# A change to a kernel

A Trainium2 kernel in Tile. Each change is traced through the code before it is run; then its result is given, and at the end why.

## The inputs

From the reference program:

~~~python
kernel_name = 'mk_conv_seq_d1_conv_nchw384_a830e4'
def setup_inputs(seed: int = 0):
    np.random.seed(seed)
    _w = jnp.asarray
    def _rec_inputs():
        import jax
        import jax.numpy as jnp
        _gk = jax.random.key(seed)
        x = -0.0005058 + 1 * jax.random.normal(jax.random.fold_in(_gk, 1), (4, 384, 48, 48), jnp.float32)
        return x
    x = _rec_inputs()
    def _L0_conv_setup():
        import jax, jax.numpy as jnp
        import numpy as np
        from jax import lax
        DIM = 384
        NUM_HEADS = 8
        HEAD_DIM = DIM // NUM_HEADS
        KS = 7
        LN_EPS = 1e-06
        BN_EPS = 1e-05
        def _layernorm(t, g, b):
            mu = jnp.mean(t, axis=-1, keepdims=True)
            var = jnp.mean(jnp.square(t - mu), axis=-1, keepdims=True)
            return (t - mu) * lax.rsqrt(var + LN_EPS) * g + b
        key = jax.random.key(seed)
        ks = jax.random.split(key, 8)
        B, C, H, W = (4, DIM, 48, 48)
        x = jax.random.normal(ks[0], (B, C, H, W), dtype=jnp.float32)
        conv_w = jax.random.normal(ks[1], (C, 1, KS, KS), dtype=jnp.float32) * (1.0 / KS)
        bn_gamma = jnp.ones((C,), jnp.float32)
        bn_beta = jnp.zeros((C,), jnp.float32)
        bn_mean = jnp.zeros((C,), jnp.float32)
        bn_var = jnp.ones((C,), jnp.float32)
        ln_gamma = jnp.ones((C,), jnp.float32)
        ln_beta = jnp.zeros((C,), jnp.float32)
        qkv_w = jax.random.normal(ks[2], (3 * C, C), dtype=jnp.float32) * C ** (-0.5)
        qkv_b = jnp.zeros((3 * C,), jnp.float32)
        proj_w = jax.random.normal(ks[3], (C, C), dtype=jnp.float32) * C ** (-0.5)
        proj_b = jnp.zeros((C,), jnp.float32)
        return dict(x=x, conv_w=conv_w, bn_gamma=bn_gamma, bn_beta=bn_beta, bn_mean=bn_mean, bn_var=bn_var, ln_gamma=ln_gamma, ln_beta=ln_beta, qkv_w=qkv_w, qkv_b=qkv_b, proj_w=proj_w, proj_b=proj_b)
    _L0_conv_all = _L0_conv_setup()
    _L0_conv_in = {k: v for k, v in _L0_conv_all.items() if k in ('conv_w', 'bn_gamma', 'bn_beta', 'bn_mean', 'bn_var', 'ln_gamma', 'ln_beta', 'qkv_w', 'qkv_b', 'proj_w', 'proj_b', )}
    del _L0_conv_all
    return {
        "x": x,
        "L0_conv_conv_w": _L0_conv_in["conv_w"],
        "L0_conv_bn_gamma": _L0_conv_in["bn_gamma"],
        "L0_conv_bn_beta": _L0_conv_in["bn_beta"],
        "L0_conv_bn_mean": _L0_conv_in["bn_mean"],
        "L0_conv_bn_var": _L0_conv_in["bn_var"],
        "L0_conv_ln_gamma": _L0_conv_in["ln_gamma"],
        "L0_conv_ln_beta": _L0_conv_in["ln_beta"],
        "L0_conv_qkv_w": _L0_conv_in["qkv_w"],
        "L0_conv_qkv_b": _L0_conv_in["qkv_b"],
        "L0_conv_proj_w": _L0_conv_in["proj_w"],
        "L0_conv_proj_b": _L0_conv_in["proj_b"],
    }
~~~

## The kernel

This version passes the check below. Parts that the changes do not touch are left out, as marked.

~~~python
# ... lines 1 to 12 stand in the diff
P = 128
NH = 8
HD = 48
KS = 7
LN_EPS = 1e-6
BN_EPS = 1e-5
SAFE = 1e15
RG = 8
BATCH = 6
NSLOT = 12
# ... lines 23 to 29 stand in the diff
    heads = a[0:288].rearrange("(c h d) f -> h d c f", c=3, h=2)
    tails = a[288:384].rearrange("(h c r) f -> h r c f", h=2, c=3)
    return [(0, heads[0]), (48, tails[0]), (64, heads[1]), (112, tails[1])]
@with_exitstack
def unshifted_pass(
    ctx: ExitStack,
    tc: tile.TileContext,
    x: bass.AP,
    conv_w: bass.AP,
    bn: bass.AP,
    ln: bass.AP,
    ln_pair: bass.AP,
    qk_b: bass.AP,
    v_b: bass.AP,
    qkv_wT: bass.AP,
    proj_wT: bass.AP,
    proj_b: bass.AP,
    out: bass.AP,
    inside: bass.AP,
    judge,
):
    nc = tc.nc
    B, C, N = x.shape
    W = 48
    H = N // W
    CC = C // P
    G = RG * W
    NG = N // G
    NB = G // P
    NP = NH // 2
    KB = N // P
    SCALE = float(HD) ** -0.5
    HA = HD + 1
    NT = B * NG
    PAD = KS // 2
    const = ctx.enter_context(tc.tile_pool(name="const", bufs=1))
# ... lines 66 to 82 stand in the diff
        for p0, piece in segments(src):
            queue.dma_start(out=dst[p0 : p0 + piece.shape[0]], in_=piece)
    xn = {}
    def place_x(b, g):
        xn[b, g] = big.tile([P, CC, G], F32, tag=f"xn{g}", name=f"xn{b}_{g}")
# ... lines 88 to 91 left out
    def load_slab(b, g, parts=1):
        first, end = max(0, g * RG - PAD), min(H, (g + 1) * RG + PAD)
        t = work.tile([P, CC, (RG + 2 * PAD) * W], F32, tag="slab", name=f"slab{b}_{g}")
        edges = (first, (g + 1) * RG, end) if parts == 2 else (first, end)
        for a, e in zip(edges, edges[1:]):
            load_packed(t[:, :, (a - first) * W : (e - first) * W], x[b, :, a * W : e * W])
        slabs[b, g] = (t, first, end)
    loads = ExitStack()
    loads.enter_context(
        tc.manual_schedule(engines={mybir.EngineType.SP, mybir.EngineType.Pool})
    )
    nc.scalar.preload_act_table_set("natural_log_exp_and_others")
    T0 = KS * KS
    natural = const.tile([P, CC, T0 + 1], F32, tag="natural", name="natural")
    norms = const.tile([P, 4, CC], F32, tag="norms", name="norms")
    vec = const.tile([P, CC, T0 + 1], F32, tag="vec", name="vec")
    cw, shift = vec[:, :, 0:T0], vec[:, :, T0]
    of_ln = const.tile([P, 2, CC], F32, tag="of_ln", name="of_ln")
    gain, beta = of_ln[:, 0], of_ln[:, 1]
    inv = const.tile([P, CC], F32, tag="inv", name="inv")
    neg_half = const.tile([P, CC], F32, tag="neg_half", name="neg_half")
    qk_vec = const.tile([P, 2, CC], F32, tag="qk_vec", name="qk_vec")
    vbp = const.tile([P, CC, 1], F32, tag="vbp", name="vbp")
    pb = const.tile([P, CC], F32, tag="pb", name="pb")
    ident = const.tile([P, P], F32, tag="ident", name="ident")
    mean_w = const.tile([P, P], F32, tag="mean_w", name="mean_w")
    eps = const.tile([P, 1], F32, tag="eps", name="eps")
    nc.gpsimd.memset(neg_half, -0.5)
    make_identity(nc, ident)
    nc.gpsimd.memset(mean_w, 1.0 / C)
    nc.gpsimd.memset(eps, LN_EPS)
# ... lines 123 to 129 stand in the diff
            for j, queue in enumerate(queues):
                r = 64 * j
                queue.dma_start(out=dst[r : r + HD], in_=src[j, :, :, 0:CC])
                for c in range(CC):
                    queue.dma_start(
                        out=dst[r + HD : r + 64, :, c], in_=src[j, 16 * c : 16 * c + 16, :, CC]
# ... lines 136 to 142 left out
    for c in range(CC):
        for r, n, first in ((0, HD, 0), (64, HD, 1), (48, 16, 6), (112, 16, 7)):
            head = first + 2 * c if first < 6 else first
            ch = head * HD + (16 * c if first >= 6 else 0)
            while n:
                part = min(n, P - ch % P)
# ... lines 149 to 155 stand in the diff
            packing[:, pairs.index((c, cc)), r : r + n], ident[:, r0 : r0 + n]
        )
    nc.vector.tensor_mul(inv, inv, norms[:, 0])
    nc.vector.tensor_mul(natural[:, :, T0], norms[:, 2], inv)
    nc.vector.tensor_sub(natural[:, :, T0], norms[:, 1], natural[:, :, T0])
    for c in range(CC):
        nc.vector.tensor_scalar(
            natural[:, c, 0:T0], taps_in[:, c], inv[:, c : c + 1], None, ALU.mult
        )
    def pack():
        m = two_banks()[:, 0, 0 : CC * (T0 + 1)].rearrange("p (c v) -> p c v", c=CC)
        for c in range(CC):
            mine = [pair for pair in pairs if pair[0] == c]
            for pair in mine:
                nc.tensor.matmul(
                    m[:, c, :],
                    lhsT=packing[:, pairs.index(pair), :],
                    rhs=natural[:, pair[1], :],
                    start=pair == mine[0],
                    stop=pair == mine[-1],
                )
        nc.scalar.copy(vec, m)
    w_qk = const.tile([P, CC, 2, CC, P], F32, tag="w_qk", name="w_qk")
    w_v = const.tile([P, CC, C], F32, tag="w_v", name="w_v")
    w_o = const.tile([P, CC, C], F32, tag="w_o", name="w_o")
# ... lines 181 to 189 stand in the diff
    for g in range(1, NG):
        load_x(0, g)
    load_by_pair(qk_vec, qk_b, (nc.gpsimd, nc.gpsimd))
    with nc.allow_non_contiguous_dma(reason="a few vectors, once"):
# ... lines 194 to 199 left out
    def window(slab, a, g, first, end, c, tap):
# ... lines 201 to 205 left out
        img = slab[:, c, : (end - first) * W].rearrange("p (h w) -> p h w", w=W)
        a = a.rearrange("p (h w) -> p h w", w=W)
        return (
            img[:, r0 + dy - first : r1 + dy - first, c0 + dx : c1 + dx],
            a[:, r0 - g * RG : r1 - g * RG, c0:c1],
        )
    def conv_ops(t):
        b, g = divmod(t, NG)
# ... lines 214 to 220 stand in the diff
        order = [(tap, c) for tap in taps for c in range(CC)]
        if t == 0:
            mine = [(tap, 0) for tap in taps[PE_TAPS:]]
            order = [o for o in order if o[1]] + mine
        for tap, c in order:
            part = window(slab, acc[:, c, :], g, first, end, c, tap)
            if not part:
                continue
            src, dst = part
            weight = cw[:, c, tap : tap + 1]
            if tap == taps[0]:
                nc.vector.tensor_scalar(
                    dst, src, weight, shift[:, c : c + 1], ALU.mult, ALU.add
                )
            else:
                nc.vector.scalar_tensor_tensor(dst, src, weight, dst, ALU.mult, ALU.add)
# ... lines 237 to 242 left out
    def first_products():
        first_sum = two_banks()[:, 0, :G]
        slab, first, end = slabs[0, 0]
        for i, tap in enumerate(taps[:PE_TAPS]):
            src, part = window(slab, first_sum, 0, first, end, 0, tap)
            nc.tensor.matmul(
                part, lhsT=diagonal(i), rhs=src, start=i == 0, stop=i == PE_TAPS - 1
            )
        return first_sum
    def norm_slots(t):
        return (6, 9) if t else (8, 10)
# ... lines 254 to 260 stand in the diff
            )
        if g:
            time -= {(2, 0): 0.7, (4, 1): 1.4}.get((s, half), 0.0)
        if t == 0:
            time -= {(7, 1): 1.1, (8, 1): 1.4, (9, 1): 1.1, (11, 0): 5.0}.get((s, half), 0.0)
        elif t + 1 < NT:
            time -= {(5, 1): 2.3, (6, 1): 2.2, (7, 1): 2.3, (9, 0): 0.4, (10, 0): 4.5}.get(
                (s, half), 0.0
            )
        return max(0.3, time)
# ... lines 271 to 277 stand in the diff
            time -= {1: 0.4, 3: 2.6}.get(h, 0.0)
        return time - {(1, 1): 2.7, (2, 1): 1.4}.get((g, h), 0.0)
    points, room = [], []
    for t in range(NT):
# ... lines 282 to 291 left out
    def plan(done):
        done = float(done)
        given = round(done)
        for i, point in enumerate(points):
            ahead = [(sum(room[i:end]), n - done) for end, n in due if end > i]
            rate = max((n / time for time, n in ahead[: 2 * NG]), default=0.0)
# ... lines 298 to 300 left out
    def convolve(*point):
        for _ in range(share[point]):
            next(stream)
# ... lines 304 to 306 left out
    class Norm:
        def __init__(self, src):
            self.src = src
            self.buf = work.tile([P, CC, G], F32, tag="sq", name="sq")
        def squares(self, at=slice(0, G)):
            nc.scalar.activation(self.buf[:, :, at], self.src[:, :, at], AF.Square)
        def square_jobs(self):
            for c in range(CC):
                yield lambda c=c: nc.scalar.activation(
                    self.buf[:, c, :], self.src[:, c, :], AF.Square
                )
        def add(self, src):
            nc.vector.tensor_add(self.buf[:, 0, :], src[:, 0, :], src[:, 1, :])
            nc.vector.tensor_add(self.buf[:, 0, :], self.buf[:, 0, :], src[:, 2, :])
        def sum(self):
            self.add(self.src)
        def sum_squares(self):
            self.add(self.buf)
        def mean(self, m=None):
# ... lines 326 to 332 stand in the diff
        def mean_of(self, src, at):
            self.m = two_banks()[:, 0, :G]
            project(self.m[:, at], lambda c: mean_w, lambda c: src[:, c, at])
        def centre(self, raw=None, at=slice(0, G)):
            raw = self.src if raw is None else raw
            nc.vector.tensor_sub(
                self.src[:, :, at], raw[:, :, at], over_chunks(self.m[:, at])
            )
        def root(self, at=slice(0, G)):
            y, u = self.buf[:, 1, at], self.buf[:, 2, at]
            nc.scalar.activation(u, self.m[:, at], AF.Ln, bias=eps)
            nc.scalar.activation(y, u, AF.Exp, scale=-0.5)
            nc.scalar.activation(u, y, AF.Square, scale=0.5**0.5)
        def newton(self, at=slice(0, G)):
            y, u = self.buf[:, 1, at], self.buf[:, 2, at]
            nc.vector.scalar_tensor_tensor(u, self.m[:, at], eps, u, ALU.add, ALU.mult)
            nc.vector.scalar_tensor_tensor(y, u, -1.5, y, ALU.add, ALU.mult)
            return over_chunks(y)
        def out(self):
            part = work.tile([P, few], F32, tag="part", name="part")
            parts = dram.tile([32, 4, few], F32, tag="parts", name="parts")
            self.four = work.tile([P, 4 * few], F32, tag="four", name="four")
            nc.vector.transpose(self.buf[:, 1, :], self.buf[:, 0, :])
            nc.vector.tensor_reduce(
                part, self.buf[:, 1, :].rearrange("p (k i) -> p k i", i=32), AX.X, ALU.add
            )
            nc.sync.dma_start(out=parts.rearrange("i q k -> q i k"), in_=part)
# ... lines 360 to 365 left out
        def few_in(self):
            self.v = work.tile([P, few], F32, tag="few", name="few")
            nc.vector.tensor_reduce(
                self.v, self.four.rearrange("p (q k) -> p k q", k=few), AX.X, ALU.add
            )
        def few_centre(self):
# ... lines 372 to 374 left out
            nc.vector.scalar_tensor_tensor(
                self.src, over_chunks(m), -1.0 / C, self.src, ALU.mult, ALU.add
            )
        def few_variance(self):
            self.few_in()
            nc.vector.tensor_scalar(self.v, self.v, 1.0 / C, LN_EPS, ALU.mult, ALU.add)
        def few_root(self):
            self.y = work.tile([P, few], F32, tag="few_y", name="few_y")
            self.u = work.tile([P, few], F32, tag="few_u", name="few_u")
# ... lines 384 to 386 left out
        def few_newton(self):
            u, y = self.u, self.y
            nc.vector.tensor_mul(u, u, self.v)
            nc.vector.scalar_tensor_tensor(y, u, -1.5, y, ALU.add, ALU.mult)
            nc.vector.transpose(self.buf[:, 2, :], spread(y))
            return over_chunks(self.buf[:, 2, :])
        def scale(self, rs, at=slice(0, G)):
            part = self.src[:, :, at]
            nc.vector.scalar_tensor_tensor(part, part, -1.0, rs, ALU.mult, ALU.mult)
    def project(dst, weights, src, n=G):
# ... lines 397 to 415 stand in the diff
        def value(blk, r):
            project(
                r[:, :C],
                lambda c: src[:, c, blk * P : (blk + 1) * P],
                lambda c: w_v[:, c, :],
            )
            yield
            nc.scalar.copy(v[:, blk, :, 0:HD], r[:, :C].rearrange("p (h d) -> p h d", d=HD))
            yield
# ... lines 425 to 435 stand in the diff
            queries_of_group.append(r)
            yield
            if u == CC - 1:
                for i, q in enumerate(queries_of_group):
                    nc.scalar.activation(
                        src[:, i, :], q[:, :G], AF.Identity, bias=qkb[:, 0, i : i + 1]
                    )
            yield
        def output(co, r):
            project(r[:, :G], lambda c: w_o[:, c, co * P : (co + 1) * P], lambda c: ao[:, c, :])
# ... lines 446 to 450 left out
        if ao is not None:
            todo += [(output, i) for i in range(CC)]
        while todo:
            r = two_banks()
            steps = [f(i, r[:, j, :]) for j, (f, i) in enumerate(todo[:2])]
            todo = todo[2:]
            for _ in range(2):
                for step in steps:
                    next(step)
                yield
    def both(making):
        next(making)
        next(making)
    qkb = const.tile([P, 2, CC], F32, tag="qkb", name="qkb")
    row = work.tile([P, CC, G], F32, tag="rb", name="row", bufs=1)[:, 0]
    rows = {}
    def of_row(i):
        return slice(32 * i, 32 * i + 1)
    def shift_rows():
        r = two_banks()
        for c in range(CC):
            for i in range(3):
                nc.tensor.matmul(
                    r[of_row(i), 0, :C],
                    lhsT=beta[:, c : c + 1],
                    rhs=staged[i][:, c, :],
# ... lines 477 to 479 left out
        rows.update((i, r[of_row(i), 0, :C]) for i in range(3))
    def rows_out():
        for i in (1, 2, 0):
            dst = row[of_row(i)].rearrange("o (u h d) -> o u h d", u=CC, h=2)
            nc.scalar.copy(
                dst[:, :, :, 0:HD], rows[i][:, 0:288].rearrange("o (u h d) -> o u h d", h=2, d=HD)
            )
            nc.scalar.copy(
                dst[:, :, :, HD:64],
                rows[i][:, 288:384].rearrange("o (h u r) -> o u h r", h=2, r=16),
            )
    def columns():
        r, r2 = two_banks(), two_banks()
# ... lines 493 to 503 left out
    def scale_values(*chunks):
        for c in chunks:
            nc.scalar.mul(w_v[:, c], staged[2][:, c], gain[:, c : c + 1])
    def scale_rows(i, c):
        heads = staged[i][:, c, 0:288].rearrange("p (u h d) -> p u h d", h=2, d=HD)
        tails = staged[i][:, c, 288:384].rearrange("p (h u r) -> p h u r", h=2, r=16)
# ... lines 510 to 513 left out
    def key_bias(m):
        nc.vector.tensor_add(qkb[:, 1, :], qk_vec[:, 1, :], m[1])
        nc.vector.tensor_add(vbp[:, :, 0], vbp[:, :, 0], m[2])
    def query_bias(m):
# ... lines 518 to 524 stand in the diff
                lambda c: w_o[:, c, co * P : (co + 1) * P],
                lambda c: vbp[:, c, :],
            )
        added = const.tile([P, CC], F32, tag="inv", name="added")
        nc.scalar.copy(added, m)
        return added
    queries = {}
    def local_end(t, rs):
        acc = accs[t]
        nc.vector.scalar_tensor_tensor(acc, acc, -1.0, rs, ALU.mult, ALU.mult)
    def query_end(t):
        acc = accs.pop(t)
        q = xn[divmod(t, NG)]
        q3 = work.tile([P, G], F32, tag="qt", name=f"qt{t}")
        queries[t] = q, q3
        for c in range(CC):
            nc.vector.scalar_tensor_tensor(
# ... lines 542 to 553 stand in the diff
            den = dram.tile([NH, G], F32, tag="den", name=f"den{t}")
            outputs[t] = ao, ao3, den
# ... lines 556 to 568 stand in the diff
        if p == NP - 1:
            for c in range(CC):
                for r in (0, 64):
                    nc.sync.dma_start(
                        out=ao[r + HD : r + 64, c, :], in_=ao3[r + 16 * c : r + 16 * c + 16]
                    )
    def divide(t):
        few = NH * G // P
        rd = work.tile([P, few], F32, tag="rd", name="rd")
        rb = work.tile([P, CC, G], F32, tag="rb", name="rb", bufs=1)
        rden = dram.tile([NH, G], F32, tag="rden", name=f"rden{t}")
# ... lines 580 to 585 left out
        for j in range(2):
            r = 64 * j
            last = rden[6 + j : 7 + j].rearrange("o (x n) -> o x n", x=1)
            nc.sync.dma_start(
                out=rb[r : r + HD], in_=heads[j : j + 1].to_broadcast([HD, CC, G])
            )
# ... lines 592 to 598 stand in the diff
            out=xr, in_=x[b, :, g * G : (g + 1) * G].rearrange("(c p) n -> p c n", p=P)
        )
        residuals[t] = xr
    held = {}
    def hold(t):
        held[t] = dram.tile([P, CC, G], F32, tag=f"held{t % NG}", name=f"held{t}", bufs=1)
# ... lines 605 to 611 stand in the diff
        return ao
    def finish(t, co, m, queue=nc.sync):
        b, g = divmod(t, NG)
        xr = residuals[t]
        nc.vector.scalar_tensor_tensor(
            xr[:, co, :], m, pb[:, co : co + 1], xr[:, co, :], ALU.add, ALU.add
        )
        queue.dma_start(
            out=out[b, co * P : (co + 1) * P, g * G : (g + 1) * G], in_=xr[:, co, :]
        )
# ... lines 622 to 678 stand in the diff
        nonlocal n_first
        n_first += n
        for _ in range(n):
            next(stream)
    def add_products():
        a = accs[0][:, 0, :]
        nc.vector.scalar_tensor_tensor(a, first_sum, shift[:, 0:1], a, ALU.add, ALU.add)
    def warm(n):
        m = two_banks()[:, 0, 0:P]
        for _ in range(n):
            nc.tensor.matmul(m, lhsT=mean_w, rhs=ident, start=True, stop=True)
    warm(WARM)
    blocks = [slice(i * P, (i + 1) * P) for i in range(NB)]
    raw = slabs[0, 0][0]
    norm = Norm(xn[0, 0])
    for at in blocks:
        norm.mean_of(raw, at)
        norm.centre(raw, at)
        norm.squares(at)
    for i, at in enumerate(blocks):
        norm.mean_of(norm.buf, at)
        norm.root(at)
        norm.scale(norm.newton(at), at)
# ... lines 702 to 712 left out
    next(making)
# ... lines 714 to 724 left out
    next(making)
# ... lines 726 to 730 left out
    norm.sum_squares()
    norm.mean()
    norm.root()
    both(making)
# ... lines 735 to 740 stand in the diff
        making = from_x(0, g)
        both(making)
        assert not last or n_first >= each - PE_TAPS
        norm = Norm(accs[0] if last else xn[0, g + 1])
# ... lines 745 to 761 left out
        convolve_first(6 if last else 10)
        if last:
            local_end(0, norm.newton())
# ... lines 765 to 781 stand in the diff
                before = t - NG + gk
                load_residual(before)
                making = from_x(b, gk, before, ao if gk < NG - 1 else outputs[before][0])
                new = NG - later(b) + gk if gk < later(b) else None
                old = norms_x.get(gk - 1)
                both(making)
                convolve("kv", t, gk, 0)
                if new is not None:
                    norms_x[gk] = Norm(xn[b, new])
                    norms_x[gk].sum()
                    norms_x[gk].out()
# ... lines 793 to 796 left out
                if gk == 1:
                    query_end(t)
                    rb = divide(t - 1)
                if gk == 2:
                    last_ao = outputs[t - 1][0]
                    nc.vector.tensor_mul(last_ao, last_ao, rb)
                convolve("kv", t, gk, 1)
                both(making)
                convolve("kv", t, gk, 2)
                if new is not None:
                    norms_x[gk].few_centre()
                    norms_x[gk].squares()
                both(making)
                convolve("kv", t, gk, 3)
                if old:
                    old.scale(old.few_newton())
                both(making)
                convolve("kv", t, gk, 4)
                if new is not None:
# ... lines 816 to 821 stand in the diff
        next_image = b + 1 < B
# ... lines 823 to 831 stand in the diff
                load_x(b + 1, g - later(b + 1))
            if s == NSLOT - 4 and g == NG - 1:
                if next_image:
                    ao = fetch(t - g)
# ... lines 836 to 842 stand in the diff
                        aos.append(fetch(t - g + i) if i < g else outputs[t][0])
            if coming and s == X_SLOTS[1] + 1:
                norm_x.scale(norm_x.few_newton())
            if following and s == second + 1:
# ... lines 847 to 852 stand in the diff
                jobs.extend(norm.square_jobs())
            if coming and s == X_SLOTS[1]:
                norm_x.few_variance()
# ... lines 856 to 873 stand in the diff
                norm.few_centre()
            if s == OUT_SLOT and g:
                ao = outputs[t - 1][0]
                nc.vector.tensor_mul(ao, ao, rb)
# ... lines 878 to 885 left out
            if following and s == first - 1:
                norm = Norm(accs[t + 1])
                norm.sum()
                if t:
                    norm.out()
            if following and s == first + 1:
# ... lines 892 to 900 stand in the diff
            judge[1](two_banks()[:, 0, :])
        r, r2 = two_banks(), two_banks()
        parts = r[:, 0, :G], r[:, 1, :G], r2[:, 0, :G]
        for co, m in enumerate(parts):
            project(m, lambda c: w_o[:, c, co * P : (co + 1) * P], lambda c: ao[:, c, :])
        for co, m in enumerate(parts):
# ... lines 907 to 917 left out
def conv_attention(tc: tile.TileContext, *args):
    nc = tc.nc
    few = NH * RG * 48 // P
    with tc.tile_pool(name="keep", bufs=1) as keep:
# ... lines 922 to 931 left out
        def count(m):
            counts.append(m[0:1, :few])
            nc.tensor.matmul(counts[0], lhsT=ones, rhs=outside, start=True, stop=True)
        def decide():
            nc.vector.tensor_reduce(total, counts[0], AX.X, ALU.add)
# ... lines 937 to 943 left out
def shifted_pass(
    ctx: ExitStack,
    tc: tile.TileContext,
    x: bass.AP,
    conv_w: bass.AP,
    bn: bass.AP,
    ln: bass.AP,
    ln_pair: bass.AP,
    qk_b: bass.AP,
    v_b: bass.AP,
    qkv_wT: bass.AP,
    proj_wT: bass.AP,
    proj_b: bass.AP,
    out: bass.AP,
):
    nc = tc.nc
    B, C, N = x.shape
    W = 48
    H = N // W
    CC = C // P
    G = RG * W
    NG = N // G
    NB = G // P
    NP = NH // 2
    KB = N // P
    SCALE = float(HD) ** -0.5
    HA = HD + 1
    KP = 64 + HA
    const = ctx.enter_context(tc.tile_pool(name="const", bufs=1))
    work = ctx.enter_context(tc.tile_pool(name="work", bufs=2))
    kv = ctx.enter_context(tc.tile_pool(name="kv", bufs=NG + 1))
    ps_s = ctx.enter_context(tc.tile_pool(name="ps_s", bufs=2, space=bass.MemoryType.PSUM))
    ps_o = ctx.enter_context(tc.tile_pool(name="ps_o", bufs=1, space=bass.MemoryType.PSUM))
    ps_m = ctx.enter_context(tc.tile_pool(name="ps_m", bufs=3, space=bass.MemoryType.PSUM))
# ... lines 978 to 980 left out
    def load_x(b):
        t = const.tile([P, CC, N], F32, tag="x", name=f"x{b}")
# ... lines 983 to 986 left out
    ident = const.tile([P, P], F32, tag="ident", name="ident")
    make_identity(nc, ident)
    neg_half = const.tile([P, NB], F32, tag="neg_half", name="neg_half")
    nc.gpsimd.memset(neg_half, -0.5)
    def load(name, src, shape):
        t = const.tile(shape, F32, tag=name, name=name)
        nc.scalar.dma_start(out=t, in_=src)
# ... lines 994 to 998 left out
    vb = load("vb", v_b.to_broadcast([P, C]), [P, C])
    ln_p = const.tile([P, 2, NP], F32, tag="ln_p", name="ln_p")
    qkb = const.tile([P, 2, NP], F32, tag="qkb", name="qkb")
    nc.gpsimd.memset(ln_p, 0.0)
    nc.gpsimd.memset(qkb, 0.0)
    ones = const.tile([1, NP], F32, tag="ones", name="ones")
    nc.gpsimd.memset(ones, 1.0)
    for j in range(2):
        r = 64 * j
        nc.scalar.dma_start(out=ln_p[r : r + HD], in_=ln_pair[j])
        nc.scalar.dma_start(out=qkb[r : r + HD], in_=qk_b[j])
        nc.scalar.dma_start(out=qkb[r + HD : r + HA, 1, :], in_=ones)
    nc.vector.tensor_add(qkb[:, 0, :], qkb[:, 0, :], ln_p[:, 1, :])
    w_qk = const.tile([P, CC, 2, NH, 64], F32, tag="w_qk", name="w_qk")
    w_v = const.tile([P, CC, C], F32, tag="w_v", name="w_v")
    w_o = const.tile([P, CC, C], F32, tag="w_o", name="w_o")
    nc.gpsimd.memset(w_qk, 0.0)
    for c in range(CC):
        rows = qkv_wT[c * P : (c + 1) * P, :]
        for i in (1, 0):
            nc.scalar.dma_start(
                out=w_qk[:, c, i, :, 0:HD],
                in_=rows[:, i * C : (i + 1) * C].rearrange("p (h d) -> p h d", d=HD),
            )
        nc.scalar.dma_start(out=w_v[:, c, :], in_=rows[:, 2 * C :])
        nc.scalar.dma_start(out=w_o[:, c, :], in_=proj_wT[c * P : (c + 1) * P, :])
    inv = const.tile([P, CC], F32, tag="inv", name="inv")
    shift = const.tile([P, CC], F32, tag="shift", name="shift")
# ... lines 1027 to 1033 left out
    def normalized(src, dst):
        xt = work.tile([P, NB, C], F32, tag="xt", name="xt")
# ... lines 1036 to 1038 left out
        for blk in range(NB):
# ... lines 1040 to 1044 left out
        for blk in range(NB):
# ... lines 1046 to 1052 left out
        for blk in range(NB):
# ... lines 1054 to 1062 left out
    def x_normalized(b, g):
        xs = x_tiles[b]
        kept = {}
        def dst(xt, blk):
# ... lines 1067 to 1072 left out
        for c in range(CC):
# ... lines 1074 to 1078 left out
            nc.scalar.activation(
# ... lines 1080 to 1082 left out
                bias=ln_sb[:, 1, c : c + 1],
# ... lines 1084 to 1087 left out
    def pair_projection(xnT, which, p, dst):
        ps = psum()
# ... lines 1090 to 1098 left out
    keys, values = {}, {}
    def kv_part(b, g):
# ... lines 1101 to 1107 left out
        for blk in range(NB):
            ps = psum()
# ... lines 1110 to 1123 left out
        keys[b, g], values[b, g] = k, v
    taps = sorted(range(KS * KS), key=lambda t: t != KS * KS // 2)
    queries, residuals = {}, {}
    def q_part(b, g):
        xs = x_tiles[b]
        xr = work.tile([P, CC, G], F32, tag="xr", name=f"xr{b}_{g}")
        nc.gpsimd.tensor_copy(xr, xs[:, :, g * G : (g + 1) * G])
        residuals[b, g] = xr
        acc = work.tile([P, CC, G], F32, tag="acc", name="acc", bufs=1)
        for c in range(CC):
            img = xs[:, c, :].rearrange("p (h w) -> p h w", w=W)
            a = acc[:, c, :].rearrange("p (h w) -> p h w", w=W)
            for t in taps:
# ... lines 1137 to 1141 left out
                src = img[:, r0 + dy : r1 + dy, c0 + dx : c1 + dx]
                dst = a[:, r0 - g * RG : r1 - g * RG, c0:c1]
# ... lines 1144 to 1159 left out
        qs = []
# ... lines 1161 to 1176 left out
        queries[b, g] = qs
    def max_part(b, g, p):
        q = queries[b, g][p]
        part = work.tile([P, 2 * NB, NG], F32, tag="part", name="part")
        for blk in range(NB):
# ... lines 1182 to 1196 left out
        nc.vector.tensor_reduce(neg, part, AX.X, ALU.max, negate=True)
# ... lines 1198 to 1209 left out
    def pair_output(b, g, p, osb):
        if p == 0:
            outputs[b, g] = work.tile([P, NB, NH, HD], F32, tag="ao", name="ao", bufs=1)
        ao = outputs[b, g]
        tp = psum()
        ot = tp[:, :G].rearrange("p (t h d) -> p t h d", t=NB, h=2)
        for blk in range(NB):
# ... lines 1217 to 1229 left out
    def group_output(b, g):
        ao = outputs.pop((b, g))
        xr = residuals.pop((b, g))
# ... lines 1233 to 1243 left out
        for co in range(CC):
            ps = psum()
# ... lines 1246 to 1262 left out
        for _ in range(n):
# ... lines 1264 to 1274 left out
    def attention(b, g, p, ahead, units):
# ... lines 1276 to 1279 left out
        def weigh(kb, pt):
            for j in range(2):
                r = 64 * j
                nc.tensor.matmul(
                    o[r : r + HA, :G],
                    lhsT=values[b, kb // NB][:, kb % NB, 2 * p + j, :],
                    rhs=pt[:, j, :],
                    start=kb == 0,
                    stop=kb == KB - 1,
                )
        last = None
        for kb in range(KB):
            s = ps_s.tile([P, 2, 512], F32, tag="s", name="s")
            blk = kb % NB
# ... lines 1294 to 1302 left out
            pt = work.tile([P, 2, G], F32, tag="pt", name="pt", bufs=3)
# ... lines 1304 to 1324 left out
        for _ in max_part(b, 0, 0):
# ... lines 1326 to 1348 left out
def kernel(**inputs):
# ... lines 1350 to 1353 left out
    B, C, H, W = x.shape
# ... lines 1355 to 1376 left out
    for name, a in laid.items():
        a = np.ascontiguousarray(a)
        arrays[f"in_{name}_dram"] = a
        args.append(
            nc.dram_tensor(
# ... lines 1382 to 1384 left out
    args.append(nc.dram_tensor("out_0_dram", (B, C, H * W), F32, kind="ExternalOutput").ap())
# ... lines 1386 to 1389 left out
~~~

## The check

Each version is built for the chip and then run in the instruction-level simulator with its race detector on. The run must end, and the outputs must be finite and agree with the reference within bounds. A version can fail by a data race, a semaphore race, a deadlock, NaN or inf, wrong values, a read of memory that it has not written, or a refusal by the build. The simulator fills memory that was never written with NaN and refuses most reads of bytes that still belong to an earlier tile. Tile gives a tile its slot at its first write; tiles of one tag take their slots in the order in which the code first writes them, while other ready work may be reordered; a deadlock over slots is found when the kernel is built. The race detector takes semaphore waits and drains, with what follows from them, as order. Queue order serves between TensorE's matmuls and transposes, except in the row-tile case below; on another engine it does not order a compute instruction's write after an earlier compute instruction's read, whatever the distance. It also counts as data races, when nothing orders them, two engines on one PSUM bank and 32-partition quadrant, reads included; two matmuls from different row tiles of one tiling mode into one bank and quadrant; and two Pool instructions in which different Q7 cores both read or both write the same 16 partitions, the cores being counted from each operand's start partition. A wait on an engine's compute instruction covers its earlier compute instructions. Most reads of SBUF or PSUM bytes last written under another tensor's name are refused, padding included.

## Change 1, to the kernel above

~~~diff
--- before.py
+++ after.py
@@ -1,12 +1,13 @@
 from collections import deque
 from contextlib import ExitStack
-from itertools import chain, cycle
+from itertools import chain
 import concourse.bass as bass
 import concourse.tile as tile
 from concourse import mybir
 from concourse.masks import make_identity
 from concourse._compat import with_exitstack
 F32 = mybir.dt.float32
+HALF = mybir.dt.float32r
 AF = mybir.ActivationFunctionType
 ALU = mybir.AluOpType
 AX = mybir.AxisListType
@@ -23,7 +24,6 @@
 X_SLOTS = 4, 7
 X_LATER = 3
 OUT_SLOT = 4
-LAG = 2
 WARM = 14
 PE_TAPS = 10
 def segments(a: bass.AP):
@@ -66,17 +66,11 @@
     big = ctx.enter_context(tc.tile_pool(name="big", bufs=1))
     work = ctx.enter_context(tc.tile_pool(name="work", bufs=2))
     dram = ctx.enter_context(tc.tile_pool(name="dram", bufs=2, space=bass.MemoryType.DRAM))
-    ps_r = ctx.enter_context(tc.tile_pool(name="ps_r", bufs=2, space=bass.MemoryType.PSUM))
-    ps_o = ctx.enter_context(tc.tile_pool(name="ps_o", bufs=2, space=bass.MemoryType.PSUM))
+    ps = ctx.enter_context(tc.tile_pool(name="ps", bufs=4, space=bass.MemoryType.PSUM))
     engines = {mybir.EngineType.PE, mybir.EngineType.DVE, mybir.EngineType.Activation}
     ctx.enter_context(tc.manual_schedule(engines=engines))
-    def ring():
-        return ps_r.tile([P, 2, 512], F32, tag="r", name="r")
-    def accumulator():
-        return ps_o.tile([P, 2, 512], F32, tag="o", name="o")
-    either = cycle((accumulator, ring))
-    def two_banks():
-        return next(either)()
+    def two_banks(name="r"):
+        return ps.tile([P, 2, 512], F32, tag="r", name=name)
     def over_chunks(a):
         return a.rearrange("p (o g) -> p o g", o=1).to_broadcast([P, CC, a.shape[-1]])
     def load_packed(dst, src, queue=nc.sync):
@@ -123,7 +117,20 @@
     one = const.tile([P, 1], F32, tag="one", name="one")
     nc.gpsimd.memset(one, 1.0)
     nc.sync.dma_start(out=norms, in_=bn)
-    taps_in = big.tile([P, CC, T0], F32, tag="kt0", name="taps_in")
+    start_up = big.tile([P, 2, N], F32, tag="ks", name="start_up", bufs=2).rearrange("p a n -> p (a n)")
+    taken = 0
+    def piece(*shape):
+        nonlocal taken
+        size = 1
+        for n in shape:
+            size *= n
+        part = start_up[:, taken : taken + size]
+        taken += size
+        names = "abc"[: len(shape)]
+        return part.rearrange(
+            f"p ({' '.join(names)}) -> p {' '.join(names)}", **dict(zip(names, shape))
+        )
+    taps_in = piece(CC, T0)
     nc.scalar.dma_start(out=taps_in, in_=conv_w)
     def load_by_pair(dst, src, queues):
         with nc.allow_non_contiguous_dma(reason="a few vectors, once"):
@@ -149,7 +156,7 @@
                 pieces.append((c, r, ch // P, ch % P, part))
                 r, n, ch = r + part, n - part, ch + part
     pairs = sorted({(c, cc) for c, _, cc, _, _ in pieces})
-    packing = big.tile([P, len(pairs), P], F32, tag="k1", name="packing")
+    packing = piece(len(pairs), P)
     nc.vector.memset(packing, 0.0)
     for c, r, cc, r0, n in pieces:
         nc.vector.tensor_copy(
@@ -181,9 +188,7 @@
     diagonals = [
         work.tile([P, 2, C], F32, tag="pt", name="pt", bufs=5) for _ in range(-(-PE_TAPS // 6))
     ]
-    staged = [
-        big.tile([P, CC, C], F32, tag=f"k{NG - 1 - i}", name=f"staged{i}") for i in range(3)
-    ]
+    staged = [piece(CC, C) for _ in range(3)]
     load_packed(staged[2], qkv_wT[:, 2 * C :])
     load_packed(staged[1], qkv_wT[:, C : 2 * C])
     load_packed(staged[0], qkv_wT[:, 0:C])
@@ -214,7 +219,7 @@
         if t + 1 < NT:
             load_slab(*divmod(t + 1, NG))
         slab, first, end = slabs[b, g]
-        acc = work.tile([P, CC, G], F32, tag="acc", name=f"acc{t}", bufs=3)
+        acc = work.tile([P, CC, G], F32, tag="acc", name=f"acc{t}")
         accs[t] = acc
         if t == 0:
             nc.vector.memset(acc[:, 0, :], 0.0)
@@ -254,7 +259,7 @@
     def spare(t, s, half):
         b, g = divmod(t, NG)
         first, second = norm_slots(t)
-        time = 3.8 - (0.7 if s % 3 == 0 and half else 0.0)
+        time = 3.6 - (0.0 if half else 0.6) - (0.6 if half and s % 3 == 1 else 0.0)
         if b + 1 < B and g >= later(b + 1):
             time -= {(3, 1): 2.3, (4, 1): 2.2, (5, 1): 2.3, (7, 0): 0.4, (8, 0): 2.6}.get(
                 (s, half), 0.0
@@ -271,7 +276,7 @@
     def later(b):
         return X_LATER + (b == 1)
     def spare_at_keys(b, g, h):
-        time = 4.6 - {0: 0.6, 4: 1.2}.get(h, 0.0)
+        time = 4.6 - {0: 0.6, 1: 0.7, 2: 1.4, 4: 1.2}.get(h, 0.0)
         if g < later(b):
             time -= {0: 2.3, 2: 2.2, 4: 2.3}.get(h, 0.0)
         if 0 < g <= later(b):
@@ -326,7 +331,7 @@
             self.m = two_banks()[:, 0, :G] if m is None else m
             nc.tensor.matmul(self.m, lhsT=mean_w, rhs=self.buf[:, 0, :], start=True, stop=True)
         def mean_kept(self):
-            m = ring()[:, 0, :G]
+            m = two_banks()[:, 0, :G]
             nc.tensor.matmul(m, lhsT=mean_w, rhs=self.buf[:, 0, :], start=True, stop=True)
             self.m = self.buf[:, 0, :]
             nc.scalar.copy(self.m, m)
@@ -397,19 +402,43 @@
         for c in range(CC):
             nc.tensor.matmul(dst, lhsT=weights(c), rhs=src(c), start=c == 0, stop=c == CC - 1)
     def gather_tails(dst, src):
-        for c in range(CC):
+        for i, c in enumerate((*range(CC), 0)):
             for r in (0, 64):
                 nc.sync.dma_start(
-                    out=dst[r + 16 * c : r + 16 * c + 16], in_=src[r + HD : r + 64, c, :]
+                    out=dst[r + 16 * i : r + 16 * i + 16], in_=src[r + HD : r + 64, c, :]
                 )
     keys, values = {}, {}
+    def keys_out(b, g, u, k):
+        at = slice(g * G, (g + 1) * G)
+        for j in range(2):
+            r = 64 * j
+            for head, rows, n in (
+                (2 * u + j, slice(0, HD), (r, r + HD)),
+                (6 + j, slice(16 * u, 16 * u + 16), (r + HD, r + 64)),
+            ):
+                nc.sync.dma_start(
+                    out=keys[b][head, rows, :, at], in_=k[n[0] : n[1]].bitcast(F32)
+                )
+    stacks = {}
+    def stack_keys(b, p, at=slice(0, N)):
+        if at.start == 0:
+            stacks[b, p] = big.tile([P, 2, N], HALF, tag="ks", name=f"ks{b}_{p}", bufs=2)
+        dst = stacks[b, p].bitcast(F32)
+        for j in range(2):
+            r, head = 64 * j, keys[b][2 * p + j]
+            nc.sync.dma_start(out=dst[r : r + HD, 0, at], in_=head[:, 0, at])
+            nc.sync.dma_start(out=dst[r + HD : r + 64, 0, at], in_=head[0:16, 1, at])
+            for i in range(2):
+                nc.sync.dma_start(
+                    out=dst[r + 32 * i : r + 32 * i + 32, 1, at], in_=head[16:HD, 1, at]
+                )
     def from_x(b, g, before=None, ao=None):
         src = xn[b, g]
-        k = big.tile([P, CC, G], F32, tag=f"k{g}", name=f"k{b}_{g}")
-        k3 = big.tile([P, G], F32, tag=f"kt{g}", name=f"kt{b}_{g}")
         flat = big.tile([P, NB * NH * HA + 64 - HA], F32, tag=f"v{g}", name=f"v{b}_{g}")
         v = flat[:, 0 : NB * NH * HA].rearrange("p (t h d) -> p t h d", t=NB, h=NH)
-        keys[b, g], values[b, g] = (k, k3), flat
+        values[b, g] = flat
+        if g == 0:
+            keys[b] = dram.tile([NH, HD, 2, N], F32, tag="keys", name=f"keys{b}")
         nc.gpsimd.memset(v[:, :, :, HD:HA], 1.0)
         nc.gpsimd.memset(flat[:, NB * NH * HA :], 0.0)
         queries_of_group = []
@@ -425,11 +454,13 @@
         def key(u, r):
             project(r[:, :G], lambda c: w_qk[:, c, 1, u, :], lambda c: src[:, c, :])
             yield
-            nc.scalar.activation(
-                k[:, u, :], r[:, :G], AF.Identity, bias=qkb[:, 1, u : u + 1]
-            )
-            if u == CC - 1:
-                gather_tails(k3, k)
+            bias = qkb[:, 1, u : u + 1]
+            k = work.tile([P, 2, G], HALF, tag="pt", name=f"k{b}_{g}_{u}", bufs=5)
+            nc.scalar.activation(k[:, 0, :], r[:, :G], AF.Identity, bias=bias)
+            nc.vector.scalar_tensor_tensor(
+                k[:, 1, :], r[:, :G], bias, k[:, 0, :], ALU.add, ALU.subtract
+            )
+            keys_out(b, g, u, k)
             yield
         def query(u, r):
             project(r[:, :G], lambda c: w_qk[:, c, 0, u, :], lambda c: src[:, c, :])
@@ -518,7 +549,7 @@
         nc.vector.tensor_add(qkb[:, 0, :], qk_vec[:, 0, :], m[0])
         nc.vector.tensor_add(qkb[:, 0, :], qkb[:, 0, :], beta)
     def output_bias():
-        m = ring()[:, 0, 0:CC]
+        m = two_banks()[:, 0, 0:CC]
         for co in range(CC):
             project(
                 m[:, co : co + 1],
@@ -542,12 +573,38 @@
                 q[:, c, :], acc[:, c, :], gain[:, c : c + 1], q[:, c, :], ALU.mult, ALU.add
             )
         gather_tails(q3, q)
+    stacked = {}
+    def query_of(t, p):
+        q, q3 = queries[t]
+        return q[:, p, :] if p < CC else q3
+    def high_queries(t, p):
+        qs = work.tile([P, 3, G], HALF, tag="qs", name=f"qs{t}_{p}", bufs=5)
+        stacked[t, p] = qs
+        nc.scalar.copy(qs[:, 0, :], query_of(t, p))
+    def low_queries(t, p):
+        qs = stacked[t, p]
+        nc.vector.tensor_sub(qs[:, 1, :], query_of(t, p), qs[:, 0, :])
+        qs = qs.bitcast(F32)
+        for j in range(2):
+            r = 64 * j
+            if p < CC:
+                nc.sync.dma_start(out=qs[r + HD : r + 64, 0:2], in_=qs[r : r + 16, 0:2])
+            for i in range(2):
+                nc.sync.dma_start(
+                    out=qs[r + 32 * i : r + 32 * i + 32, 2], in_=qs[r + 16 : r + HD, i]
+                )
     outputs = {}
     ended = []
-    def pair_out():
+    parts_of = deque()
+    def sums_out():
         if not ended:
             return
-        t, p, sums = ended[0]
+        t, p, i, sums = ended.pop()
+        if i:
+            part = work.tile([P, G], F32, tag="part_o", name=f"o{t}_{p}_{i}")
+            nc.scalar.copy(part[0 : 64 + HA], sums[0 : 64 + HA, 0, :G])
+            parts_of.append((t, p, i, part))
+            return
         if p == 0:
             ao = work.tile([P, CC, G], F32, tag="ao", name=f"ao{t}")
             ao3 = work.tile([P, G], F32, tag="aot", name=f"aot{t}", bufs=1)
@@ -556,13 +613,15 @@
         ao, ao3, den = outputs[t]
         dst = ao[:, p, :] if p < CC else ao3
         nc.scalar.copy(dst[0 : 64 + HA], sums[0 : 64 + HA, 0, :G])
-    def pair_add():
-        if not ended:
+    def sums_add():
+        if not parts_of:
             return
-        t, p, sums = ended.pop()
+        t, p, i, part = parts_of.popleft()
         ao, ao3, den = outputs[t]
         dst = (ao[:, p, :] if p < CC else ao3)[0 : 64 + HA]
-        nc.vector.tensor_add(dst, sums[0 : 64 + HA, 1, :G], dst)
+        nc.vector.tensor_add(dst, dst, part[0 : 64 + HA])
+        if i < KB // BATCH - 1:
+            return
         for j in range(2):
             r = 64 * j
             nc.sync.dma_start(out=den[2 * p + j : 2 * p + j + 1], in_=dst[r + HD : r + HA])
@@ -592,7 +651,7 @@
             nc.sync.dma_start(out=rb[r + HD : r + 64], in_=last.to_broadcast([16, CC, G]))
         return rb
     residuals = {}
-    def load_residual(t, tag="xr", bufs=2):
+    def load_residual(t, tag="qs", bufs=5):
         b, g = divmod(t, NG)
         xr = work.tile([P, CC, G], F32, tag=tag, name=f"xr{t}", bufs=bufs)
         nc.sync.dma_start(
@@ -605,7 +664,7 @@
         nc.sync.dma_start(out=held[t], in_=outputs[t][0])
     def fetch(t):
         if t < NT - NG:
-            ao = work.tile([P, CC, G], F32, tag="af", name=f"af{t}")
+            ao = work.tile([P, CC, G], F32, tag="qs", name=f"af{t}", bufs=5)
         else:
             ao = big.tile([P, CC, G], F32, tag=f"xn{t % NG}", name=f"af{t}")
         nc.sync.dma_start(out=ao, in_=held[t])
@@ -622,57 +681,45 @@
     halves = [slice(64 * i, 64 * i + 64) for i in range(2)]
     jobs = deque()
     weighing = deque()
-    sums = None
     def score(t, p, kb):
-        q, q3 = queries[t]
-        k, k3 = keys[t // NG, kb // NB]
-        blk = kb % NB
-        r = ring()
-        for j in range(2):
-            rows = slice(64 * j, 64 * j + HD)
-            kk, qq = (k[rows, p, :], q[rows, p, :]) if p < CC else (k3[rows], q3[rows])
-            for h in halves:
+        ks, qs = stacks[t // NG, p], stacked[t, p]
+        r = two_banks()
+        for i, (w, m) in enumerate(((0, 0), (0, 1), (1, 2))):
+            for j, rows in enumerate(halves):
                 nc.tensor.matmul(
-                    r[h, j, :G],
-                    lhsT=kk[:, blk * P + h.start : blk * P + h.stop],
-                    rhs=qq,
-                    start=True,
-                    stop=True,
+                    r[:, j, :G],
+                    lhsT=ks[rows, w, kb * P : (kb + 1) * P],
+                    rhs=qs[rows, m, :],
+                    start=i == 0,
+                    stop=i == 2,
                 )
         pt = work.tile([P, 2, G], F32, tag="pt", name="pt", bufs=5)
         nc.scalar.activation(pt, r[:, :, :G], AF.Exp, scale=SCALE)
         weighing.append((t, p, kb, pt))
-        if jobs:
-            jobs.popleft()()
-    def weigh():
-        nonlocal sums
+    def weigh(i, sums):
         t, p, kb, pt = weighing.popleft()
-        if kb == 0:
-            sums = accumulator()
-        for i, h in enumerate(halves):
-            for j in range(2):
-                first = (kb % NB * NH + 2 * p + j) * HA
-                nc.tensor.matmul(
-                    sums[halves[j], i, :G],
-                    lhsT=values[t // NG, kb // NB][h, first : first + 64],
-                    rhs=pt[h, j, :],
-                    start=kb == 0,
-                    stop=kb == KB - 1,
-                )
-        if kb == KB - 1:
-            ended.append((t, p, sums))
-    def attend(t, s, half):
+        for j in range(2):
+            first = (kb % NB * NH + 2 * p + j) * HA
+            nc.tensor.matmul(
+                sums[halves[j], 0, :G],
+                lhsT=values[t // NG, kb // NB][:, first : first + 64],
+                rhs=pt[:, j, :],
+                start=i == 0,
+                stop=i == BATCH - 1,
+            )
+    def score_batch(t, s):
         p, k0 = s // (KB // BATCH), s % (KB // BATCH) * BATCH
-        n = BATCH // 2
-        for kb in range(k0 + n * half, k0 + n * half + n):
+        for kb in range(k0, k0 + BATCH):
             score(t, p, kb)
-            if len(weighing) > LAG:
-                weigh()
-    def rest():
-        while weighing:
-            weigh()
+    def weigh_batch(t, s):
+        p, i = s // (KB // BATCH), s % (KB // BATCH)
         while jobs:
             jobs.popleft()()
+        sums = two_banks("o")
+        for n in range(BATCH):
+            weigh(n, sums)
+        ended.append((t, p, i, sums))
+        sums_out()
     stream = chain(*(conv_ops(t) for t in range(NT)))
     n_first = 0
     def convolve_first(n):
@@ -735,6 +782,7 @@
     convolve_first(4)
     norm.scale(norm.newton())
     both(making)
+    stack_keys(0, 0, slice(0, G))
     convolve_first(7)
     for g in range(1, NG):
         last = g == NG - 1
@@ -765,17 +813,18 @@
         else:
             norm.scale(norm.newton())
         both(making)
+        stack_keys(0, 0, slice(g * G, (g + 1) * G))
         if not last:
             convolve_first(7)
     query_end(0)
+    high_queries(0, 0)
+    low_queries(0, 0)
     nc.vector.tensor_add(pb, pb, added)
     plan(n_first - (each - PE_TAPS))
     for t in range(NT):
         b, g = divmod(t, NG)
         if g == 0 and b:
-            rest()
-            pair_out()
-            pair_add()
+            sums_add()
             load_x(b, NG - 1)
             norms_x = {}
             for gk in range(NG):
@@ -816,6 +865,11 @@
                     norms_x[gk].sum_squares()
                     norms_x[gk].out()
                 both(making)
+                stack_keys(b, 0, slice(gk * G, (gk + 1) * G))
+                if gk == NG - 2:
+                    high_queries(t, 0)
+                if gk == NG - 1:
+                    low_queries(t, 0)
                 if gk < NG - 2:
                     ao = fetch(before + 1)
         following = t + 1 < NT
@@ -823,9 +877,15 @@
         coming = next_image and g >= later(b + 1)
         first, second = norm_slots(t)
         for s in range(NSLOT):
-            attend(t, s, 0)
-            if s % (KB // BATCH) == 0:
-                pair_out()
+            score_batch(t, s)
+            pair, third = divmod(s, KB // BATCH)
+            if third == 0:
+                if pair < NP - 1:
+                    stack_keys(b, pair + 1)
+                elif g < NG - 1:
+                    stack_keys(b, 0)
+            if third == 1 and pair < NP - 1:
+                high_queries(t, pair + 1)
             if s == 2 and g:
                 rb = divide(t - 1)
             if s == 0 and coming:
@@ -836,7 +896,7 @@
                     for gx in range(NG - later(b + 1), NG - 1):
                         load_x(b + 1, gx)
                 else:
-                    places = [("acc", 3)] * 3 + [("sq", 2)] * 2 + [("xr", 2)]
+                    places = [("acc", 2)] * 2 + [("sq", 2)] * 2 + [("ao", 2)] + [("qs", 5)]
                     aos = []
                     for i in range(NG):
                         load_residual(t - g + i, *places[i])
@@ -847,6 +907,7 @@
                 local_end(t + 1, norm.few_newton() if t else norm.newton())
                 if g < NG - 1:
                     query_end(t + 1)
+                    high_queries(t + 1, 0)
             if coming and s == X_SLOTS[0] + 1:
                 jobs.extend(norm_x.square_jobs())
             if following and s == first + 1:
@@ -856,18 +917,21 @@
             if t and following and s == second:
                 norm.few_variance()
             convolve("slot", t, s, 0)
+            sums_add()
             if t == 0 and s in (first, second):
                 norm.mean_kept()
-            attend(t, s, 1)
-            if s % (KB // BATCH) == 0:
-                pair_add()
             if coming and s == X_SLOTS[1]:
                 norm_x.few_root()
             if following and s == second:
                 norm.few_root() if t else norm.root()
             if s == first and t == 0:
                 norm.centre()
+            weigh_batch(t, s)
             convolve("slot", t, s, 1)
+            if third == 1 and pair < NP - 1:
+                low_queries(t, pair + 1)
+            if following and s == second + 1 and g < NG - 1:
+                low_queries(t + 1, 0)
             if coming and s == X_SLOTS[0]:
                 norm_x.few_centre()
             if t and following and s == first:
@@ -892,9 +956,7 @@
                 norm.sum_squares()
                 if t:
                     norm.out()
-    rest()
-    pair_out()
-    pair_add()
+    sums_add()
     for before in range(NT - NG, NT):
         ao = aos[before % NG]
         if before == NT - NG + 3:
~~~

### Trace

1. The hunks in order.
- `HALF` = float32r; `cycle`, `LAG` gone.
- PSUM: `ps_r` and `ps_o` (2 slots each) become `ps`, 4 slots of 2 banks, tag "r".
- `start_up` in tag "ks" (2 slots) holds `taps_in`, `packing`, `staged`.
- `acc`: bufs 3 to 2.
- `spare` and `spare_at_keys`: new time constants.
- `gather_tails`: a fourth copy.
- Keys go through `k` (tag "pt"), DRAM `keys`, then `ks`; `stack_keys`.
- `qs` tag, 5 slots, also for `xr` and `af`; `high_queries`, `low_queries`.
- `sums_out`/`sums_add`; `score_batch`, `weigh_batch`.
- Main loop reordered; `places` for the last image.

2. Does `start_up` fit? `taps_in` takes 147 columns. The pairs are (0,0),(0,2),(1,0),(1,1),(1,2),(2,1),(2,2), so `packing` takes 896. `staged` takes 3·1152 = 3456. The sum 4499 is under 2·2304 = 4608. Each piece is written before it is read, under the one name. It closes.

3. Is the split product right? Plane 0 of `ks` is K_hi in rows 0–47 and K_lo[0:16] in rows 48–63; plane 1 is K_lo[16:48] twice. Plane 0 of `qs` is q_hi with q_hi[0:16] repeated in rows 48–63, plane 1 the same for q_lo, plane 2 is q_hi[16:48] then q_lo[16:48]. The products (0,0), (0,1), (1,2) give all four hi/lo terms over 48 dimensions. For p = 3 the fourth copy in `gather_tails` (i = 3, c = 0) fills rows 48–63 of `q3`; for p < 3 the DMA in `low_queries` does. Every row of `ks` and `qs` is written. It closes.

4. Are the operands legal? `k[:, 1, :]` reads one PSUM tensor (`r`) and one SBUF tensor, and waits on ScalarE's `k[:, 0, :]`, so the two engines do not meet in the bank. The DMAs use `bitcast(F32)` on both sides, so no cast is asked of HWDGE. Whether the builder wants a float32r matmul operand produced as float32r by the DMA too, the Trainium skill does not say.

5. PSUM: score pair j sits in row tile 64j and writes bank j, so row tiles do not share a bank within a tile. `weigh` uses all 128 rows and column tiles 0 and 64. A slot passes on only after its reader's release. It closes.

6. Can six `pt` in five slots lock? ScalarE's exp 6 waits for `weigh(0)`. TensorE has issued score 6 by then without needing exp 6, and `weigh(0)` needs exp 1 and a "r" slot; only r6 (and `m` of `mean_kept`) can still be held, so two of four are free. exp 6 then runs. It closes.

7. `ks` slots: at s = 0 `stack_keys(b, 1)` takes the slot of the old tile, whose scores have been issued; pairs alternate, and at s = 9 `stack_keys(b, 0)` takes pair 2's slot. `parts_of` holds at most one entry: the part of s is added at s + 1, and the last before `divide(t - 1)` at s = 2. `qs` at the image change holds `af`, `xr`, and one query tile, with each predecessor's last reader emitted earlier. These close.

8. Space, in bytes per partition. const ≈ 21000. big: xn 27648, v 28608, ks 36864. work: slab 16128, acc 9216, sq 9216, pt 15360, qs 23040, rb 4608, ao 9216, aot 1536, qt 3072, part_o 3072, small tiles ≈ 1200. The sum is about 209800 against about 208 KiB, less a few unseen small tiles. It fits, narrowly.

9. `acc` with two slots: can the convolution stream run so far ahead that it wants a third? The slot of acc(t+1) is freed by `query_end(t + 1)`, which runs at `s == second + 1` = 10 of t. VectorE is under `manual_schedule`, so it runs in code order. If `next(stream)` first writes acc(t+3) before that, it waits for a later instruction of its own engine.

10. How far ahead does `plan` go? It takes `rate = max(n / time ...)` over the coming deadlines, which is the smallest steady rate that meets them all. The key phase is spare room that carries no deadline of its own, so work moves into it. Room of the key phase at b = 2: 6·19.1 − 3·6.8 − 3·3.0 − 4.1 = 81.1. Room of a slot group: 76.8 before deductions; g = 0 about 66.9, g = 1, 2 about 64.8, g = 3–5 about 57.

11. Take the deadline as slot 5 (`norm.sum()` at `first - 1`). From that deadline in the last group of b = 1: 28.2 left in the group, 81.1 for keys, then the six groups of b = 2 up to slot 5 of g = 5, about 449 in all for six tiles. The rate is 6/449 = 0.0134 tiles per unit. At the start of t's slots (t the first of the image) the stream is (28.2 + 81.1)·0.0134 = 1.46 tiles past acc(t). acc(t+1) is complete and acc(t+2) half done. Its slot was free, since `query_end(t)` ran at gk = 1.

12. acc(t+3) begins at 2.0, that is 40 units into the slots. Slots 0–5 hold about 35.7, so this is about slot 6 or 7. `local_end(t + 1)` and `query_end(t + 1)` come at slot 10, some 15 to 20 units later. Both slots of "acc" then hold acc(t+1) and acc(t+2), neither released. VectorE's first write of acc(t+3) waits for `query_end(t + 1)` behind it on VectorE. With three slots the same lead fits: it peaks near 2.2, below 3.

13. What could undo step 12: lines 282–291 and 298–300, which set `due` and `share`, are left out. A cap on the lead there would close it; the printed `rate` line has none, and the diff alters nothing there while the slot count falls.

14. `places` reuses "acc" twice, "sq" twice, "ao" once, "qs" once at s = 8 of the last group; the tiles there before have had their last readers by then, as far as printed. No fault.

15. Weighing: the layouts, PSUM and the batch order hold. The one place that does not close is "acc" with two slots under a stream that leads by about two tiles after a key phase. It would be found at the build as a slot cycle. The float32r operand rule is a lesser risk. The forecast is a deadlock, with the hidden planner lines as the main doubt.

Verdict before the run: it deadlocks (chance of passing: 42 in 100).

### Result

The version deadlocked.

~~~text
DeadlockException: Deadlock detected!
Tile v2_0_15635 (needed by I-15637, InstMemset from kernel.py::442) is waiting for a slot of tag 'v0' of pool 'big' (bufs=1); all of that tag's slots are held by v1_0_7997.
Tile v2_1_15775 (needed by I-15776, InstMemset from kernel.py::442) is waiting for a slot of tag 'v1' of pool 'big' (bufs=1); all of that tag's slots are held by v1_1_8137.
Tile v2_2_15938 (needed by I-15939, InstMemset from kernel.py::442) is waiting for a slot of tag 'v2' of pool 'big' (bufs=1); all of that tag's slots are held by v1_2_8301.
Tile v2_3_16080 (needed by I-16081, InstMemset from kernel.py::442) is waiting for a slot of tag 'v3' of pool 'big' (bufs=1); all of that tag's slots are held by v1_3_8444.
Tile v2_4_16214 (needed by I-16215, InstMemset from kernel.py::442) is waiting for a slot of tag 'v4' of pool 'big' (bufs=1); all of that tag's slots are held by v1_4_8588.
Tile v2_5_16347 (needed by I-16348, InstMemset from kernel.py::442) is waiting for a slot of tag 'v5' of pool 'big' (bufs=1); all of that tag's slots are held by v1_5_8729.
Tile acc9_9668 (needed by I-9669, InstTensorScalarPtr from kernel.py::237) is waiting for a slot of tag 'acc' of pool 'work' (bufs=2); all of that tag's slots are held by acc7_7494, acc8_8668.
Tile r_9803 (needed by I-9804, InstMatmult from kernel.py::689) is waiting for a slot of tag 'r' (without tag= or offset=, a tile's tag is its name) of pool 'ps' (bufs=4); all of that tag's slots are held by o_9755, r_9776, r_9785, r_9794.
Tile ks1_1_10014 (needed by I-10015, InstDMACopy from kernel.py::429) is waiting for a slot of tag 'ks' of pool 'big' (bufs=2); all of that tag's slots are held by ks1_0_9730, ks1_3_9452.
Tile slab1_5_10888 (needed by I-10889, InstDMACopy from kernel.py::78) is waiting for a slot of tag 'slab' of pool 'work' (bufs=2); all of that tag's slots are held by slab1_3_8663, slab1_4_9663.
[cut]
~~~

## Trying a fix

Steps 9 to 12 found this fault, one image earlier than they computed: `acc9` is wanted while `acc7` and `acc8` hold both slots, and its number 9668 lies before `ks1_0_9730`, written at `s` = 9 of `t` = 6, ahead of `query_end(7)` at `s` = 10.

~~~diff
--- before.py
+++ after.py
@@ -304,7 +304,10 @@
             share[point] = round(done) - given
             given = round(done)
+    owed = 0
     def convolve(*point):
-        for _ in range(share[point]):
-            next(stream)
+        nonlocal owed
+        owed += share[point]
+        while owed and next(stream):
+            owed -= 1
     few = G // 32
     def spread(s):
@@ -721,5 +724,11 @@
         ended.append((t, p, i, sums))
         sums_out()
-    stream = chain(*(conv_ops(t) for t in range(NT)))
+    def conv_stream():
+        for t in range(NT):
+            while len(accs) > 1:
+                yield False
+            for _ in conv_ops(t):
+                yield True
+    stream = conv_stream()
     n_first = 0
     def convolve_first(n):
~~~

No third `acc` starts before `accs.pop(t)`, and held steps stay in `owed` until `query_end` frees a slot. Tile t + 3 may start at slot 10 of t and is due at slot 5 of t + 2, so no deadline should be lost. Space stays near 209800 bytes; a third slot of 4608 would exceed the about 208 KiB. Bursts of owed steps change only the order on VectorE. The float32r operands and a later fault hidden by this one are the main risks. Chance of passing: 66 in 100.

The patched version passed the check.

The pass confirms that the build no longer locks over slots and that outputs agree; it was not run on a chip. The patch cures the fault and keeps both "acc" slots, giving up the stream's lead into a third tile. A cap on the stream's lead in `plan` is another place, but a cap on `rate` alone could miss a deadline, as `rate` is the largest of the demands. That no deadline is lost rested on the left-out lines that set `due`; the outputs that agree bear it out. The forecast's "may start at slot 10 of t" is false at `g == NG - 1`: there `query_end` of tile t + 1 runs at `gk == 1`. At t = 0 it is slot 11, as `norm_slots(0)` gives `second` = 10. Its "change only the order on VectorE" is false too: a held first step of a tile also defers the `load_slab` call in `conv_ops`, whose copies are issued from `nc.sync`.

## Why change 1 failed

VectorE is under `manual_schedule`, so it keeps code order. A write that needs a slot must therefore stand after the instruction of the same engine that frees it, or the build finds a cycle. The rule comes from the code and the message. Before the change `bufs=3` on "acc" gave the stream a slot of its own beyond the two tiles still unreleased.

On a chip. The build stops while the instructions are being ordered, so no program exists and nothing reaches a chip.

The trace in hindsight. Steps 9 to 12 decided it, and they hold in substance, for image 1 as for the image 2 that they worked.

Step 12 is false in "Slots 0–5 hold about 35.7": by `spare` they hold 6·6.6 − 1.2 − 2.3 = 36.1, which changes nothing. Step 11 is false in "28.2 left in the group": after slot 5 of that group `spare` leaves 4.4 + 3.3 + 4.0 + 6.2 + 3.3 + 6.6 = 27.8, and the lead of 1.46 tiles stays. Step 9 gives slot 10 of t for every `query_end(t + 1)`; that is false at t = 0 (slot 11) and at `g == NG - 1` (`gk == 1`), and neither is the case that locked.

Steps 10 and 11 rest on left-out lines, those that set `due` and `share`, as step 13 said. The failing run settles that doubt: no cap there stops the lead. The patched version passed, so the float32r doubt of step 4 did not become a fault in the check.

To carry over. When a change removes a slot from a tag whose tiles a planned stream writes ahead, count how many tiles ahead the stream stands at the instruction that releases the oldest. If one in-order engine must make both the new write and the release, a lead beyond the slot count is a cycle.
